# A change to a kernel

A Trainium2 kernel in raw Bass. Each change is traced through the code before it is run; then its result is given, and at the end why.

## The inputs

From the reference program:

~~~python
kernel_name = 'mk_gnn_preln_d4_gnn_r8_3bf275'
~~~

The reference program's inputs, by name, type and shape:

~~~text
x: float32 [6250, 64]
src: int32 [200000]
dst: int32 [200000]
edge_type_8: int32 [200000]
edge_weight: float32 [200000]
L0_gnn_w1: float32 [64, 64]
L0_gnn_b1: float32 [64]
L0_gnn_w2: float32 [64, 64]
L0_gnn_b2: float32 [64]
L1_gnn_W1: float32 [128, 64]
L1_gnn_b1: float32 [64]
L1_gnn_W2: float32 [64, 64]
L1_gnn_b2: float32 [64]
L2_gnn_W_self: float32 [64, 64]
L2_gnn_b_self: float32 [64]
L2_gnn_W_neigh: float32 [64, 64]
L2_gnn_b_neigh: float32 [64]
L3_gnn_basis1: float32 [4, 64, 64]
L3_gnn_comp1: float32 [8, 4]
L3_gnn_root1: float32 [64, 64]
L3_gnn_bias1: float32 [64]
L3_gnn_basis2: float32 [4, 64, 64]
L3_gnn_comp2: float32 [8, 4]
L3_gnn_root2: float32 [64, 64]
L3_gnn_bias2: float32 [64]
~~~

## The kernel

This version passes the check below. Parts that the changes do not touch are left out, as marked.

~~~python
import concourse.bass as bass
from concourse import mybir
from contextlib import ExitStack
N = 6250
E = 200000
D = 64
T = 8
NB = 4
P = 128
J = 50
NPAD = P * J
ST = 2
GH = 2
G = ST * GH
SH = P * GH
SC = ST * SH
K = 4
NI = -(-E // (SC * K))
NS = NI * K
EP = NS * SC
EH = EP // ST
NCH = NS * G
AW = D + T
JG = 10
NG = J // JG
HB = 16
NHB = NCH // HB
PEEL = 2
EPS = 1e-5
ROUND = 1.5 * 2.0 ** 23
def gnn_kernel(nc, x, src, dst, typ, wgt, dst_row, prev_row, typ_row,
               gcn_w1, gcn_b1, gcn_w2, gcn_b2,
               edge_w1, edge_b1, edge_w2, edge_b2,
               self_wT, self_b, neigh_wT, neigh_b,
               basis1, comp1, root1, bias1, basis2, comp2, root2, bias2, out):
    f32, f16, bf16, i32 = mybir.dt.float32, mybir.dt.float16, mybir.dt.bfloat16, mybir.dt.int32
    ALU = mybir.AluOpType
    ACT = mybir.ActivationFunctionType
    AX = mybir.AxisListType
    tab = nc.dram_tensor("node_table", [NPAD, D], f32).ap()
    ytab = nc.dram_tensor("typed_table", [NPAD * T, D], f32).ap()
    spread = nc.dram_tensor("spread_table", [EP + NPAD, AW], f32).ap()
    scans = nc.dram_tensor("scan_rows", [EP, D], f32).ap()
    flags_d = nc.dram_tensor("keep_and_type_rows", [2, EP], bf16).ap()
    with ExitStack() as ctx:
        def sb(name, shape, dt=f32):
            return ctx.enter_context(nc.sbuf_tensor(name, shape, dt))
        def sem(name):
            return ctx.enter_context(nc.semaphore(name))
# ... lines 50 to 67 left out
        csum = sb("csum", [P, J])
        pre = sb("pre", [P, 1])
        st = [sb(f"st{n}", [P, J]) for n in range(3)]
        end_i = sb("end_i", [P, J], i32)
        start_i = sb("start_i", [P, J], i32)
        def part(t, n, w=NCH):
            return t[:, :, :].rearrange("p j d -> p (j d)")[:, n * w:n * w + w]
# ... lines 75 to 93 left out
        com = [sb(f"com{n}", [P, T, NB]) for n in range(2)]
        idx = sb("idx", [P, K, G], i32)
        gat = sb("gat", [P, K, GH, ST, D])
        flags = sb("flags", [P, 2, K, SH], bf16)
        keep = flags[:, 0, :, :]
        typb = flags[:, 1, :, :]
        dmp = sb("dmp", [P, K, ST, GH, D])
        scn = sb("scn", [P, 2, SH])
        cross = sb("cross", [P, J])
        mid = sb("mid", [P, D])
        share = sb("share", [P, JG, D])
        crow = [sb(f"crow{n}", [P, P]) for n in range(2)]
        oh = sb("oh", [P, 2, P, HB], f16)
        ol = sb("ol", [P, 2, J, HB], f16)
        olt = sb("olt", [P, 2, J * T, G], f16)
        tsl = sb("tsl", [P, 2, JG * D])
        cuts = [K * G * AW] + [2 * G * D] * 2 + [2 * SH] * 5
        shared = sb("shared", [P, max(sum(cuts), 2 * 5 * T * D)])
        at = [sum(cuts[:n]) for n in range(len(cuts))]
        axe = shared[:, 0:cuts[0]].rearrange("p (k t g d) -> p k t g d", k=K, t=ST, g=GH)
        axf, axl = (shared[:, a:a + c].rearrange("p (b g t d) -> p b g t d", b=2, g=GH, t=ST)
                    for a, c in zip(at[1:3], cuts[1:3]))
        fil, fit, tpr, hsm, zed = (shared[:, a:a + c].rearrange("p (b n) -> p b n", b=2)
                              for a, c in zip(at[3:], cuts[3:]))
# ... lines 118 to 122 left out
        ps = ctx.enter_context(nc.psum_tensor("ps", [P, 8 * 512], f32))
        def bank(n, w=512):
            return ps[:, 512 * n:512 * n + w]
        def wide(n):
            return ps[:, 1024 * n:1024 * n + JG * D]
# ... lines 128 to 144 left out
        s_pre = sem("partition_prefix_summed")
        s_endi = sem("end_index_ready")
        s_sprd = sem("spread_rows_ready")
        s_scat = sem("spread_rows_scattered")
        s_ends = [sem(f"end_rows_gathered{g}") for g in range(NG)]
        s_idx = sem("index_slots_filled")
        s_gat = [sem(f"rows_gathered{k}") for k in range(K)]
        s_scl = sem("rows_scaled")
        s_turn = sem("rows_transposed")
        s_scan = sem("superchunks_scanned")
        s_back = sem("scans_transposed_back")
        s_evac = sem("scan_rows_evacuated")
        s_dump = [sem(f"scan_rows_dumped{k}") for k in range(K)]
        s_keep = [sem(f"keep_loaded{h}") for h in range(K // 2)]
        s_axe = [sem(f"spread_rows_loaded{h}") for h in range(K // 2)]
        s_axc = sem("spread_rows_split")
        s_cross = sem("crossing_rows_masked")
        s_crs = sem("crossing_rows_summed")
        s_mid = sem("middle_row_loaded")
        s_fil = sem("target_rows_filled")
        s_hsum = sem("edge_hidden_summed")
# ... lines 166 to 180 left out
        s_rt = sem("sqrt_done")
        s_iota = sem("first_iotas_made")
        s_cen = sem("gpsimd_chain")
        s_go = sem("gelu_done")
        s_go_pool = sem("gathers_begun")
        s_go_pe = sem("products_begun")
        s_go_sp = sem("flag_loads_begun")
        s_fin = sem("result_ready")
        s_out = sem("result_written")
        MLP = 1
        PADDED = [s for s in range(NS - K, NS) if EH + s * SH >= E]
        NPASS = 5
        idx_tab = [src_i, src_i, src_i, srct_i, srct_i]
        wgt_tab = [None, None, wgt_s, inv_s, inv_s]
        IDXF = NS + K
        ORDER_T, ORDER_M = [], []
# ... lines 197 to 214 left out
        BY_VECTOR = [key for key in ORDER_T if key[0] != "g2"]
        PLAIN = [key for key in ORDER_M if key[0] not in ("y0", "y1")]
        def product_slot(key):
            return 3 if key[0] in ("ng", "r1", "r2") else 2 + PLAIN.index(key) % 2
        def slot_read(key):
            before = [n for n, other in enumerate(PLAIN[:PLAIN.index(key)]) if product_slot(other) == product_slot(key)]
            return before[-1] + 1 if before else 0
        def features_used(c):
            if c < 2:
                return 0
            name, g = ORDER_T[c - 2]
            return ORDER_M.index(("eb" if name == "ab" else name, g)) + 1
        def plain_until(name):
            return max(n for n, key in enumerate(PLAIN) if key[0] == name) + 1
        def since(eng, semaphore, value):
            if not isinstance(value, int) or value > 0:
                eng.wait_ge(semaphore, value)
        def steps(eng, count, per, body, lag=0, tail=0):
            for i in range(PEEL):
                for k in range(per):
                    body(per * i + k, i, k, lambda n, s=per * i + k: s >= n)
            with eng.Fori(PEEL, count - tail) as i:
                for k in range(per):
                    body(i * per + k, i, k, lambda n: True)
            for i in range(count - tail, count):
                for k in range(per):
                    body(per * i + k, i, k, lambda n: True)
            for k in range(lag):
                body(per * count + k, count, k, lambda n, k=k: n > k)
        def is_at(s, unit):
            return isinstance(s, int) and s == unit
        def gathered(q, s, i, k):
            left_out = GH if NS - K + k in PADDED else 0
            return 16 * (G * (q * NI + i + 1) - left_out * (q + is_at(s, NS - K + k)))
        def lagged(i, k, lag):
            return (i if k >= lag else i - 1), (k - lag) % K
        zero_rows = EP + NPAD
        zero_per = zrow // AW * P
# ... lines 253 to 256 left out
        def _(sp):
# ... lines 258 to 265 left out
            for n, row in enumerate((keep_r, typ_r)):
                sp.dma_start(flags_d[n, :].rearrange("(p m) -> p m", p=P), row).then_inc(s_rowd, 16)
            sp.wait_ge(s_zs, 1)
            for n, (w, b) in {"g1": (gcn_w1, gcn_b1), "g2": (gcn_w2, gcn_b2),
# ... lines 270 to 274 left out
                if b is not None:
                    sp.dma_start(bias[n][:, :], b[None, :].to_broadcast([P, D])).then_inc(s_w, 16)
            for h in range(ST):
                sp.dma_start(eb2[D * h:D * h + D, :], edge_b2[:, None]).then_inc(s_w, 16)
            for n, (ba, co) in enumerate(((basis1, comp1), (basis2, comp2))):
                for h in range(2):
                    sp.dma_start(bas[n][D * h:D * h + D, :, :], ba.rearrange("b i o -> i b o")).then_inc(s_w, 16)
                sp.dma_start(com[n][:, :, :], co[None, :, :].to_broadcast([P, T, NB])).then_inc(s_w, 16)
            sp.dma_start(wgt_s[:, :], wgt).then_inc(s_w, 16)
            sp.wait_ge(s_rowd, 32)
            def table(q, rows, parts):
                for g in range(parts):
                    c = slice(g * J // parts, (g + 1) * J // parts)
                    sp.wait_ge(s_tabrdy, 1 + (q - 1) * NG + g + 1 if q else 1)
                    sp.dma_start(tab.rearrange("(p j) d -> p j d", j=J)[:, c, :], rows[:, c, :]).then_inc(s_tab, 16)
            def typed_table(m):
                rows = ytab.rearrange("(p j t) d -> p j (t d)", j=J, t=T)
                for y in range(J // 5):
                    c = 5 * y + 5
                    sp.wait_ge(s_ya, m * J + c)
                    sp.dma_start(rows[:, 5 * y:c, :], ysl[:, y % 2, :, :]).then_inc(s_yd[y % 2], 16)
            def load_flags(q, s, h):
                n_rows = 2 if q == MLP else 1
                for n in range(ST):
                    row = flags_d[0:n_rows, bass.ds(n * EH + s * SH, 2 * SH)][None, :, :].to_broadcast([D, n_rows, 2 * SH])
                    sp.dma_start(flags[D * n:D * n + D, 0:n_rows, 2 * h:2 * h + 2, :].rearrange("d r k n -> d r (k n)"),
                                 row).then_inc(s_keep[h], 16)
            def load_spread(s, h):
                for n in range(ST):
                    rows = spread[bass.ds(n * EH + s * SH, 2 * SH), :]
                    sp.dma_start(axe[:, 2 * h:2 * h + 2, n, :, :].rearrange("p k g d -> p k (g d)"),
                                 rows.rearrange("(k p g) d -> p k (g d)", k=2, g=GH)).then_inc(s_axe[h], 16)
            def edge_pass(q):
                if q == MLP:
                    sp.wait_ge(s_scat, 16 * J)
                for h in range(K // 2):
                    load_flags(q, 2 * h, h)
                    if q == MLP:
                        load_spread(2 * h, h)
                def step(s, i, k, live, more=True):
                    if live(1):
                        k1 = (k - 1) % K
                        sp.wait_ge(s_evac, q * NS + s)
                        sp.dma_start(scans.rearrange("(t e) d -> t e d", t=ST)[:, bass.ds((s - 1) * SH, SH), :]
                                     .rearrange("t (p g) d -> p t (g d)", g=GH),
                                     dmp[:, k1, :, :, :].rearrange("p t g d -> p t (g d)")).then_inc(s_dump[k1], 16)
                    if k % 2 and more:
                        sp.wait_ge(s_scan, q * NS + s + 1)
                        sp.sem_inc(s_go_sp, 1)
                        load_flags(q, s - 1 + K, k // 2)
                    if k % 2 == 0 and more and q == MLP:
                        sp.wait_ge(s_axc, s + 2)
                        load_spread(s + K, k // 2)
                steps(sp, NI - 1, K, step)
                for k in range(K + 1):
                    step(NS - K + k, NI - 1, k, lambda n: True, False)
                for k in range(K):
                    sp.wait_ge(s_dump[k], 16 * NI * (q + 1))
                sp.dma_start(mid[:, :], scans[EH - 1:EH, :].to_broadcast([P, D])).then_inc(s_mid, 16)
            table(0, ws, 1)
            edge_pass(0)
            table(1, ws, NG)
            edge_pass(1)
            table(2, hs, NG)
            edge_pass(2)
# ... lines 340 to 342 left out
            edge_pass(4)
            for g in range(NG):
                c = slice(g * JG, g * JG + JG)
                sp.wait_ge(s_fin, g + 1)
                sp.dma_start(out.rearrange("(p j) d -> p j d", j=J)[:, c, :], ws[0:N // J, c, :]).then_inc(s_out, 16)
            for h in range(K // 2):
                sp.wait_ge(s_keep[h], 32 * NI * NPASS)
            sp.wait_ge(s_out, 16 * NG)
        @block.gpsimd
        def _(pool):
            loose = {"allow_small_or_imprecise_dtypes": True}
            nc.gpsimd.iota(iota_hi[:, :, :], [[1, P], [0, HB]], base=0, channel_multiplier=0, **loose)
            nc.gpsimd.iota(iota_lo[:, :, :], [[1, J], [0, HB]], base=0, channel_multiplier=0, **loose).then_inc(s_iota, 1)
            nc.gpsimd.memset(zero[:, :], 0.0)
            for b in bd.values():
                nc.gpsimd.memset(b[:, :], 0.0)
            for w in wz:
# ... lines 360 to 369 left out
            nc.gpsimd.memset(lower[:, :], 0.0).then_inc(s_const, 1)
            pool.wait_ge(s_const, 1)
            nc.gpsimd.affine_select(out=ident[:, :], in_=ident[:, :], compare_op=ALU.not_equal, fill=1.0,
                                    base=0, pattern=[[-1, P]], channel_multiplier=1)
# ... lines 374 to 376 left out
            def follow(ins):
                passed[0] += 1
                ins.then_inc(s_cen, 1)
                pool.wait_ge(s_cen, passed[0])
            def sums(rows, result):
                w = D // 2
                while w:
                    to = ws[:, :, 0:w] if w > 1 else result.unsqueeze(2)
                    follow(nc.gpsimd.tensor_tensor(to, rows[:, :, 0:w], rows[:, :, w:2 * w], ALU.add))
                    rows, w = ws, w // 2
            pool.wait_ge(s_x, 16)
            sums(xs, st[2][:, :])
            follow(nc.gpsimd.tensor_scalar(st[2][:, :], st[2][:, :], 1.0 / D, None, ALU.mult))
# ... lines 390 to 392 left out
            sums(ws, st[0][:, :])
            nc.gpsimd.tensor_scalar(st[0][:, :], st[0][:, :], 1.0 / D, EPS, ALU.mult, ALU.add).then_inc(s_sq, 1)
            def edge_pass(q):
                table = tab if q < 3 else ytab
                if q < 3:
                    pool.wait_ge(s_tab, 16 * (1 + q * NG))
                else:
                    for y in range(2):
                        pool.wait_ge(s_yd[y], 16 * NG * (q - 2))
                def step(s, i, k, live):
                    pool.wait_ge(s_idx, q * IDXF + s + 1)
                    since(pool, s_turn, q * NS + s - (K - 1))
                    pool.sem_inc(s_go_pool, 1)
                    for g in range(G):
                        if any(is_at(s, unit) for unit in PADDED) and g % ST == ST - 1:
                            continue
                        nc.gpsimd.indirect_dma_start(gat[:, k, g // ST, g % ST, :], None, table[:, :],
                                                     bass.IndirectOffsetOnAxis(ap=idx[:, k, g:g + 1], axis=0)
                                                     ).then_inc(s_gat[k], 16)
                steps(pool, NI, K, step, tail=1)
                for k in range(K):
                    pool.wait_ge(s_dump[k], 16 * NI * (q + 1))
                if q == 0:
                    pool.wait_ge(s_endi, 1)
                for j in range(J):
                    nc.gpsimd.indirect_dma_start(es[:, j, :], None, scans[:, :],
                                                 bass.IndirectOffsetOnAxis(ap=end_i[:, j:j + 1], axis=0)
                                                 ).then_inc(s_ends[j // JG], 16)
            edge_pass(0)
            pool.wait_ge(s_zero, 16 * zero_parts)
            for j in range(J):
                if j % JG == 0:
                    pool.wait_ge(s_sprd, j // JG + 1)
                nc.gpsimd.indirect_dma_start(spread[:, :], bass.IndirectOffsetOnAxis(ap=start_i[:, j:j + 1], axis=0),
                                             ax[:, j, :], None).then_inc(s_scat, 16)
            for q in range(1, NPASS):
                edge_pass(q)
        @block.scalar
        def _(act):
            act.wait_ge(s_zs, 1)
            act.wait_ge(s_edge, 16)
            act.wait_ge(s_x, 16)
            for z in range(zero_parts):
                r = min(zero_per, zero_rows - z * zero_per)
# ... lines 437 to 439 left out
            def root(c=slice(0, J)):
                roots[0] += 1
                act.wait_ge(s_sq, roots[0])
                nc.scalar.activation(st[1][:, c], st[0][:, c], ACT.Sqrt).then_inc(s_rt, 1)
            def keep_transposed(name, g):
                c = ORDER_T.index((name, g))
                act.wait_ge(s_lt, c + 1)
                since(act, s_lm, features_used(c))
                nc.scalar.copy(tsl[:, c % 2, :], wide(c % 2)).then_inc(s_lc, 1)
            def typed(m, g, some=range(JG)):
                for j in range(g * JG + some[0], g * JG + some[-1] + 1):
                    act.wait_ge(s_ym, m * J + j + 1)
                    y = j // 5
                    since(act, s_yd[y % 2], 16 * (m * NG + y // 2))
                    nc.scalar.copy(ysl[:, y % 2, j % 5, :], bank(4 + j % 2)).then_inc(s_ya, 1)
            def group(g):
                return slice(g * JG, g * JG + JG)
            def edge_pass(q):
                lag = 3 if q == MLP else 1
                def step(s, i, k, live):
                    b = k % 2
                    if q == MLP and live(0):
                        act.wait_ge(s_axe[k // 2], 32 * (i + 1))
                        since(act, s_turn, q * NS + s - 1)
                        for to, first in ((axf, 0), (axl, T)):
                            last = nc.scalar.copy(to[:, b, :, :, :].rearrange("p g t d -> p t g d"),
                                                  axe[:, k, :, :, first:first + D])
                        last.then_inc(s_axc, 1)
                    if q == MLP and live(1):
                        act.wait_ge(s_hsum, s)
                        nc.scalar.activation(hsm[:, 1 - b, :], hsm[:, 1 - b, :], ACT.Relu).then_inc(s_relu, 1)
                    if q == MLP and live(2):
                        act.wait_ge(s_mlp, s - 1)
                        since(act, s_scan, q * NS + s - 3)
                        nc.scalar.activation(zed[:, b, :], bank(6, SH), ACT.Relu,
                                             bias=eb2[:, 0:1]).then_inc(s_zed, 1)
                        act.wait_ge(s_wsum, s - 1)
                        nc.scalar.copy(inv_s[:, bass.ds((s - 2) * G, G)], bank(7, G)).then_inc(s_wev, 1)
                    if live(lag):
                        i1, k1 = lagged(i, k, lag)
                        act.wait_ge(s_back, q * NS + s - lag + 1)
                        since(act, s_dump[k1], 16 * (q * NI + i1))
                        nc.scalar.copy(dmp[:, k1, :, :, :],
                                       bank(2 + k1 % 2, G * D).rearrange("p (g t d) -> p t g d", g=GH, t=ST)
                                       ).then_inc(s_evac, 1)
                steps(act, NI, K, step, lag)
            root()
            root()
            act.wait_ge(s_w, 16 * n_w)
            edge_pass(0)
            root()
            for t in range(NG + 2):
# ... lines 492 to 497 left out
                if t < NG:
                    act.wait_ge(s_le, PLAIN.index(("g1", t)) + 1)
                    nc.scalar.activation(hs[:, group(t), :], hs[:, group(t), :], ACT.Gelu).then_inc(s_go, 1)
                if 0 <= t - 1 < NG:
# ... lines 502 to 527 left out
            edge_pass(4)
            act.wait_ge(s_zero, 16 * zero_parts)
        @block.vector
        def _(dve):
            v = nc.vector
            chained, roots = [0], [0]
            def link(ins):
                chained[0] += 1
                ins.then_inc(s_v, 1)
                dve.wait_ge(s_v, chained[0])
            def root_input(made):
                made.then_inc(s_sq, 1)
            def rsqrt(result, c=slice(0, J)):
                roots[0] += 1
                dve.wait_ge(s_rt, roots[0])
                link(v.reciprocal(result, st[1][:, c]))
            def cols(a, w=J):
                return a.unsqueeze(2).to_broadcast([P, w, D])
            def rows(a, n=J):
                return a[:, :].unsqueeze(1).to_broadcast([P, n, D])
            def group(g):
                return slice(g * JG, g * JG + JG)
            def centre(c):
                link(v.tensor_reduce(out=st[0][:, c], in_=xs[:, c, :], axis=AX.X, op=ALU.add))
                link(v.tensor_scalar(st[2][:, c], st[0][:, c], 1.0 / D, None, ALU.mult))
                link(v.tensor_tensor(hs[:, c, :], xs[:, c, :], cols(st[2][:, c], JG), ALU.subtract))
                link(v.tensor_tensor(ws[:, c, :], hs[:, c, :], hs[:, c, :], ALU.mult))
                link(v.tensor_reduce(out=st[0][:, c], in_=ws[:, c, :], axis=AX.X, op=ALU.add))
                root_input(v.tensor_scalar(st[0][:, c], st[0][:, c], 1.0 / D, EPS, ALU.mult, ALU.add))
            def norm(c):
                rsqrt(st[2][:, c], c)
                return v.scalar_tensor_tensor(out=hs[:, c, :], in0=hs[:, c, :], scalar=0.0,
                                              in1=cols(st[2][:, c], JG), op0=ALU.max, op1=ALU.mult)
            def product(name, g, write):
                key = (name, g)
                dve.wait_ge(s_lm, ORDER_M.index(key) + 1)
                write(group(g), wide(product_slot(key)).rearrange("p (j d) -> p j d", d=D)).then_inc(s_le, 1)
            def products(name, write):
                for g in range(NG):
                    product(name, g, write)
                dve.wait_ge(s_le, plain_until(name))
            def end_rows(q, g):
                c = group(g)
                dve.wait_ge(s_mid, 16 * (q + 1))
                link(v.tensor_tensor(share[:, :, :], rows(mid, JG), cols(cross[:, c], JG), ALU.mult))
                dve.wait_ge(s_ends[g], 16 * JG * (q + 1))
                link(v.tensor_tensor(es[:, c, :], es[:, c, :], share[:, :, :], ALU.max if q == MLP else ALU.add))
            def split(f, q, r):
                link(v.tensor_scalar(q, f, 1.0 / J, -(J - 1) / (2.0 * J), ALU.mult, ALU.add))
                link(v.tensor_scalar(q, q, ROUND, None, ALU.add))
                link(v.tensor_scalar(q, q, ROUND, None, ALU.subtract))
                link(v.scalar_tensor_tensor(out=r, in0=q, scalar=-float(J), in1=f, op0=ALU.mult, op1=ALU.add))
# ... lines 580 to 583 left out
            dve.wait_ge(s_iota, 1)
            def count_sources(s, i, k, live):
                b = k % 2
                since(dve, s_hist, s - 1)
                for rows_, ids, vals, w in ((oh[:, b, :, :], iota_hi, hi_s, P), (ol[:, b, :, :], iota_lo, lo_s, J)):
                    last = v.tensor_tensor(rows_, ids[:, :, :],
                                           vals[:, bass.ds(s * HB, HB)].unsqueeze(1).to_broadcast([P, w, HB]),
                                           ALU.is_equal)
                last.then_inc(s_oh, 1)
                if is_at(s, PEEL * 2 - 1):
                    dve.wait_ge(s_row, 80)
                    v.tensor_tensor(keep_r, row_d.bitcast(i32), row_p.bitcast(i32), ALU.is_equal)
                    v.tensor_copy(typ_r, row_t.bitcast(i32)).then_inc(s_flag, 1)
# ... lines 597 to 602 left out
            v.scalar_tensor_tensor(out=ws[:, :, :], in0=hs[:, :, :], scalar=0.0, in1=cols(odeg[:, :]),
                                   op0=ALU.max, op1=ALU.mult).then_inc(s_tabrdy, 1)
            def fill_index(q):
                v.tensor_copy(idx[:, :, :].rearrange("p k g -> p (k g)"), idx_tab[q][:, 0:K * G]).then_inc(s_idx, K)
# ... lines 607 to 634 left out
            def edge_pass(q):
                scale = wgt_tab[q]
                link(v.memset(scn[:, 1, SH - 1:SH], 0.0))
                if q == MLP:
                    dve.wait_ge(s_crs, 1)
                    v.tensor_copy(fil[:, 1, SH - 1:SH], bank(6, 1))
                    link(v.tensor_copy(fit[:, 1, SH - 1:SH], ps[:, 512 * 6 + 1:512 * 6 + 2]))
                def step(s, i, k, live):
                    b = k % 2
                    if live(0):
                        dve.wait_ge(s_gat[k], gathered(q, s, i, k))
                        v.tensor_copy(idx[:, k, :], idx_tab[q][:, bass.ds((s + K) * G, G)]).then_inc(s_idx, 1)
                        if scale is not None:
                            rows4 = gat[:, k, :, :, :].rearrange("p g t d -> p (g t) d")
                            v.tensor_tensor(rows4, rows4,
                                            scale[:, bass.ds(s * G, G)].unsqueeze(2).to_broadcast([P, G, D]),
                                            ALU.mult).then_inc(s_scl, 1)
                    if q == 0 and live(0):
                        since(dve, s_cc, s - 1)
                        v.tensor_tensor(oh[:, b, :, 0:G], iota_hi[:, :, 0:G],
                                        hi_s[:, bass.ds(s * G, G)].unsqueeze(1).to_broadcast([P, P, G]),
                                        ALU.is_equal)
                        v.tensor_tensor(olt[:, b, :, :], iota_lt[:, :, :],
                                        lo_s[:, bass.ds(s * G, G)].unsqueeze(1).to_broadcast([P, J * T, G]),
                                        ALU.is_equal).then_inc(s_coh, 1)
                    if q == MLP and live(0):
                        dve.wait_ge(s_turn, q * NS + s + 1)
                        dve.wait_ge(s_keep[k // 2], 32 * (q * NI + i + 1))
                        since(dve, s_fil, s)
                        v.tensor_tensor_scan(fil[:, b, :], keep[:, k, :], bank(4 + b, SH),
                                             fil[:, 1 - b, SH - 1:SH], ALU.mult, ALU.add)
                        v.tensor_tensor_scan(fit[:, b, :], keep[:, k, :], bank(4 + b)[:, SH:2 * SH],
                                             fit[:, 1 - b, SH - 1:SH], ALU.mult, ALU.add).then_inc(s_fil, 1)
                        dve.wait_ge(s_fil, s + 1)
                        since(dve, s_mlp, s - 1)
                        v.tensor_tensor(hsm[:, b, :], bank(b, SH), fil[:, b, :], ALU.add).then_inc(s_hsum, 1)
                        since(dve, s_wsum, s - 1)
                        v.scalar_tensor_tensor(out=tpr[:, b, :], in0=typb[:, k, :], scalar=typc[:, 0:1],
                                               in1=fit[:, b, :], op0=ALU.is_equal, op1=ALU.mult
                                               ).then_inc(s_tpr, 1)
                    if live(1):
                        i1, k1 = lagged(i, k, 1)
                        if q == MLP:
                            dve.wait_ge(s_zed, s)
                            values, op = zed[:, 1 - b, :], ALU.max
                        else:
                            dve.wait_ge(s_turn, q * NS + s)
                            dve.wait_ge(s_keep[k1 // 2], 32 * (q * NI + i1 + 1))
                            values, op = bank(1 - b, SH), ALU.add
                        since(dve, s_scan, q * NS + s - 1)
                        since(dve, s_back, q * NS + s - 2)
                        v.tensor_tensor_scan(scn[:, 1 - b, :], keep[:, k1, :], values,
                                             scn[:, b, SH - 1:SH], ALU.mult, op).then_inc(s_scan, 1)
                steps(dve, NI, K, step, 1, tail=1)
            edge_pass(0)
            dve.wait_ge(s_cc, NS)
            link(v.tensor_copy(cnt[:, :, :].rearrange("p j t -> p (j t)"), bank(4, J * T)))
            link(v.tensor_reduce(out=deg[:, :], in_=cnt[:, :, :], axis=AX.X, op=ALU.add))
            v.tensor_tensor_scan(csum[:, :], ones[:, :], deg[:, :], 0.0, ALU.mult, ALU.add).then_inc(s_tot, 1)
            link(v.tensor_scalar(dmask[:, :], deg[:, :], 1.0, None, ALU.min))
            dve.wait_ge(s_pre, 1)
            link(v.tensor_copy(pre[:, :], bank(6, 1)))
            link(v.tensor_scalar(csum[:, :], csum[:, :], pre[:, 0:1], None, ALU.add))
            v.tensor_scalar(end_i[:, :], csum[:, :], -1.0, 0.0, ALU.add, ALU.max).then_inc(s_endi, 1)
            link(v.tensor_tensor(st[2][:, :], csum[:, :], deg[:, :], ALU.subtract))
            link(v.tensor_tensor(st[2][:, :], st[2][:, :], nid[:, :], ALU.subtract))
            link(v.tensor_tensor(st[2][:, :], st[2][:, :], dmask[:, :], ALU.mult))
            link(v.tensor_tensor(start_i[:, :], st[2][:, :], nid[:, :], ALU.add))
            link(v.tensor_tensor(cross[:, :], csum[:, :], deg[:, :], ALU.subtract))
            link(v.tensor_scalar(cross[:, :], cross[:, :], float(EH), None, ALU.is_lt))
            link(v.scalar_tensor_tensor(out=cross[:, :], in0=csum[:, :], scalar=float(EH), in1=cross[:, :],
                                        op0=ALU.is_gt, op1=ALU.mult))
            root_input(v.tensor_scalar(st[0][:, :], deg[:, :], 1.0, None, ALU.max))
            rsqrt(gcnf[:, :])
            link(v.tensor_tensor(gcnf[:, :], gcnf[:, :], dmask[:, :], ALU.mult))
            link(v.reciprocal(meanf[:, :], st[0][:, :]))
            link(v.tensor_tensor(meanf[:, :], meanf[:, :], dmask[:, :], ALU.mult))
            link(v.tensor_scalar(cnt[:, :, :], cnt[:, :, :], 1.0, None, ALU.max))
# ... lines 713 to 773 left out
            for t in range(NG):
# ... lines 775 to 777 left out
                link(v.tensor_tensor(es[:, c, :], es[:, c, :], rs[:, c, :], ALU.add))
                v.tensor_scalar(hs[:, c, :], es[:, c, :], 0.0, None, ALU.max).then_inc(s_lin, 1)
            fill_index(4)
            dve.wait_ge(s_lin, BY_VECTOR.index(("r2", 0)))
# ... lines 782 to 791 left out
        def _(pe):
            pe.wait_ge(s_const, 2)
            def count_sources(s, i, k, live):
                b = k % 2
                pe.wait_ge(s_oh, s + 1)
                for c in range(HB):
                    last = nc.tensor.matmul(bank(0, J), oh[:, b, :, c], ol[:, b, :, c],
                                            start=is_at(s, 0) and c == 0,
                                            stop=is_at(s, NHB - 1) and c == HB - 1)
                last.then_inc(s_hist, 1)
            steps(pe, NHB // 2, 2, count_sources, tail=1)
            def turn(name, g, rows):
                key = (name, g)
                c = ORDER_T.index(key)
# ... lines 806 to 814 left out
                last.then_inc(s_lt, 1)
            def multiply(name, g, features=None):
                key = (name, g)
                c = ORDER_T.index((features or name, g))
                pe.wait_ge(s_lc, c + 1)
                since(pe, s_le, slot_read(key))
                for q in range(JG // 2):
                    last = nc.tensor.matmul(wide(product_slot(key))[:, q * P:q * P + P],
                                            tsl[:, c % 2, q * P:q * P + P], bd[name][:, :], start=True, stop=True)
                last.then_inc(s_lm, 1)
            def products(name, rows):
                turn(name, 0, rows)
                for g in range(NG):
                    if g + 1 < NG:
                        turn(name, g + 1, rows)
                    multiply(name, g)
            def typed(m, g):
                c = ORDER_T.index((f"y{m}", g))
                pe.wait_ge(s_lc, c + 1)
                for j in range(g * JG, g * JG + JG):
                    since(pe, s_ya, m * J + j - 1)
                    q = (j - g * JG) // 2
                    last = nc.tensor.matmul(bank(4 + j % 2), tsl[:, c % 2, q * P:q * P + P],
                                            wz[m][:, j % 2, :], start=True, stop=True)
                    last.then_inc(s_ym, 1)
                pe.wait_ge(s_ym, m * J + g * JG + JG)
                pe.sem_inc(s_lm, 1)
            def edge_pass(q):
                mlp = q == MLP
                lag = 2 if mlp else 1
                scaled = sum(w is not None for w in wgt_tab[:q])
                def by_edge(a, g):
                    return a.rearrange("d (p g) -> d g p", g=GH)[:, g, :]
                def step(s, i, k, live):
                    b = k % 2
                    if live(0):
                        if wgt_tab[q] is not None:
                            pe.wait_ge(s_scl, scaled * NS + s + 1)
                        else:
                            pe.wait_ge(s_gat[k], gathered(q, s, i, k))
                        if mlp:
                            since(pe, s_hsum, s - 1)
                        else:
                            since(pe, s_scan, q * NS + s - 1)
                        pe.sem_inc(s_go_pe, 1)
                        for g in range(GH):
                            last = nc.tensor.transpose(by_edge(bank(b, SH), g),
                                                       gat[:, k, g, :, :].rearrange("p t d -> p (t d)"), ident[:, :])
                        if mlp:
                            pe.wait_ge(s_axc, s + 1)
                            since(pe, s_tpr, s - 1)
                            pe.sem_inc(s_go_pe, 1)
                            for to, rows in ((bank(4 + b, SH), axf), (bank(4 + b)[:, SH:2 * SH], axl)):
                                for g in range(GH):
                                    last = nc.tensor.transpose(by_edge(to, g), rows[:, b, g, :, :].rearrange("p t d -> p (t d)"),
                                                               ident[:, :])
                        last.then_inc(s_turn, 1)
                    if q == 0 and live(0):
                        pe.wait_ge(s_coh, s + 1)
                        for g in range(G):
                            last = nc.tensor.matmul(bank(4, J * T), oh[:, b, :, g], olt[:, b, :, g],
                                                    start=is_at(s, 0) and g == 0,
                                                    stop=is_at(s, NS - 1) and g == G - 1)
                        last.then_inc(s_cc, 1)
                    if mlp and live(1):
                        pe.wait_ge(s_relu, s)
                        since(pe, s_zed, s - 1)
                        pe.sem_inc(s_go_pe, 1)
                        nc.tensor.matmul(bank(6, SH), bd["w2"][:, :], hsm[:, 1 - b, :],
                                         start=True, stop=True).then_inc(s_mlp, 1)
                        pe.wait_ge(s_tpr, s)
                        since(pe, s_wev, s - 1)
                        for g in range(GH):
                            last = nc.tensor.matmul(bank(7)[:, ST * g:ST * g + ST], by_edge(tpr[:, 1 - b, :], g),
                                                    pair[:, :], start=True, stop=True)
                        last.then_inc(s_wsum, 1)
                    if live(lag):
                        b1 = (k - lag) % 2
                        pe.wait_ge(s_scan, q * NS + s - lag + 1)
                        since(pe, s_evac, q * NS + s - lag - 1)
                        pe.sem_inc(s_go_pe, 1)
                        for g in range(GH):
                            last = nc.tensor.transpose(bank(2 + b1)[:, g * P:g * P + P],
                                                       by_edge(scn[:, b1, :], g), ident[:, :])
                        last.then_inc(s_back, 1)
                steps(pe, NI, K, step, lag, tail=1)
            edge_pass(0)
            pe.wait_ge(s_tot, 1)
            nc.tensor.matmul(bank(6, 1), lower[:, :], csum[:, J - 1:J], start=True, stop=True).then_inc(s_pre, 1)
            for t in range(NG + 2):
                if t < NG:
# ... lines 906 to 946 left out
def kernel(**inputs):
# ... lines 948 to 951 left out
    a = {k: _np.asarray(v) for k, v in inputs.items()}
    def pad(row, value):
        return _np.concatenate([row, _np.full(EP - E, value, row.dtype)])
    def by_superchunk(row):
        return _np.ascontiguousarray(row.reshape(ST, NS, P, GH).transpose(2, 1, 3, 0).reshape(P, NCH))
    dst = pad(a["dst"], NPAD - 1)
    src = pad(a["src"], NPAD - 1)
    typ = pad(a["edge_type_8"], 0)
    before = _np.concatenate([_np.full(1, -1, dst.dtype), dst[:-1]])
# ... lines 961 to 974 left out
    for name, value in data:
        arrays[f"in_{name}"] = _np.ascontiguousarray(value)
        args.append(nc.dram_tensor(f"in_{name}", value.shape, _mybir.dt.from_np(value.dtype), kind="ExternalInput").ap())
    out = nc.dram_tensor("out_0", (N, D), _mybir.dt.float32, kind="ExternalOutput").ap()
# ... lines 979 to 982 left out
~~~

## The check

Each version is built for the chip and then run in the instruction-level simulator with its race detector on. The run must end, and the outputs must be finite and agree with the reference within bounds. A version can fail by a data race, a semaphore race, a deadlock, NaN or inf, wrong values, a read of memory that it has not written, or a refusal by the build. The simulator fills memory that was never written with NaN and refuses most reads of bytes that still belong to an earlier tile.

## Change 1, to the kernel above

~~~diff
--- before.py
+++ after.py
@@ -28,6 +28,7 @@
 PEEL = 2
 EPS = 1e-5
 ROUND = 1.5 * 2.0 ** 23
+MIDROW = (EH - SH * 2) * ST + (P - 1) * 2 * G + G + GH - 1
 def gnn_kernel(nc, x, src, dst, typ, wgt, dst_row, prev_row, typ_row,
                gcn_w1, gcn_b1, gcn_w2, gcn_b2,
                edge_w1, edge_b1, edge_w2, edge_b2,
@@ -97,8 +98,13 @@
         flags = sb("flags", [P, 2, K, SH], bf16)
         keep = flags[:, 0, :, :]
         typb = flags[:, 1, :, :]
+        keep8 = flags[:, :, :, :].rearrange("p r k n -> p (r k) n")
         dmp = sb("dmp", [P, K, ST, GH, D])
         scn = sb("scn", [P, 2, SH])
+        row_h = sb("row_half", [P, J])
+        row_u = sb("row_edge", [P, J])
+        row_q = sb("row_pair", [P, J])
+        row_k = sb("row_superchunk", [P, J])
         cross = sb("cross", [P, J])
         mid = sb("mid", [P, D])
         share = sb("share", [P, JG, D])
@@ -154,7 +160,7 @@
         s_scan = sem("superchunks_scanned")
         s_back = sem("scans_transposed_back")
         s_evac = sem("scan_rows_evacuated")
-        s_dump = [sem(f"scan_rows_dumped{k}") for k in range(K)]
+        s_dump = [sem(f"scan_rows_dumped{h}") for h in range(K // 2)]
         s_keep = [sem(f"keep_loaded{h}") for h in range(K // 2)]
         s_axe = [sem(f"spread_rows_loaded{h}") for h in range(K // 2)]
         s_axc = sem("spread_rows_split")
@@ -184,7 +190,6 @@
         s_go = sem("gelu_done")
         s_go_pool = sem("gathers_begun")
         s_go_pe = sem("products_begun")
-        s_go_sp = sem("flag_loads_begun")
         s_fin = sem("result_ready")
         s_out = sem("result_written")
         MLP = 1
@@ -241,6 +246,23 @@
                     body(per * i + k, i, k, lambda n: True)
             for k in range(lag):
                 body(per * count + k, count, k, lambda n, k=k: n > k)
+        def eights(eng, body, lag=0, tail=0):
+            def unit(c, n, live):
+                body(c * 2 * K + n, c * 2 + n // K, n % K, live, c, n)
+            for c in range(PEEL // 2):
+                for n in range(2 * K):
+                    unit(c, n, lambda m, s=c * 2 * K + n: s >= m)
+            with eng.Fori(PEEL // 2, NI // 2 - tail) as c:
+                for n in range(2 * K):
+                    unit(c, n, lambda m: True)
+            for c in range(NI // 2 - tail, NI // 2):
+                for n in range(2 * K):
+                    unit(c, n, lambda m: True)
+            for n in range(lag):
+                unit(NI // 2, n, lambda m, n=n: n > m)
+        def flags_loaded(q, h, i):
+            before = q * (NI // 2) + (NI // 2 if q > MLP else 0)
+            return 32 * (before + i)
         def is_at(s, unit):
             return isinstance(s, int) and s == unit
         def gathered(q, s, i, k):
@@ -293,44 +315,57 @@
                     c = 5 * y + 5
                     sp.wait_ge(s_ya, m * J + c)
                     sp.dma_start(rows[:, 5 * y:c, :], ysl[:, y % 2, :, :]).then_inc(s_yd[y % 2], 16)
-            def load_flags(q, s, h):
-                n_rows = 2 if q == MLP else 1
+            def load_flags(s, h, n_rows, w):
+                slots = keep8[:, K * h:K * h + K, :] if n_rows == 1 else flags[:, :, 2 * h:2 * h + 2, :]
                 for n in range(ST):
-                    row = flags_d[0:n_rows, bass.ds(n * EH + s * SH, 2 * SH)][None, :, :].to_broadcast([D, n_rows, 2 * SH])
-                    sp.dma_start(flags[D * n:D * n + D, 0:n_rows, 2 * h:2 * h + 2, :].rearrange("d r k n -> d r (k n)"),
-                                 row).then_inc(s_keep[h], 16)
+                    row = flags_d[0:n_rows, bass.ds(n * EH + s * SH, w * SH)][None, :, :].to_broadcast([D, n_rows, w * SH])
+                    if n_rows == 1:
+                        to = slots[D * n:D * n + D, :, :].rearrange("d k n -> d (k n)").unsqueeze(1)
+                    else:
+                        to = slots[D * n:D * n + D, :, :, :].rearrange("d r k n -> d r (k n)")
+                    sp.dma_start(to, row).then_inc(s_keep[h], 16)
             def load_spread(s, h):
-                for n in range(ST):
-                    rows = spread[bass.ds(n * EH + s * SH, 2 * SH), :]
-                    sp.dma_start(axe[:, 2 * h:2 * h + 2, n, :, :].rearrange("p k g d -> p k (g d)"),
-                                 rows.rearrange("(k p g) d -> p k (g d)", k=2, g=GH)).then_inc(s_axe[h], 16)
+                sp.dma_start(axe[:, 2 * h:2 * h + 2, :, :, :].rearrange("p k t g d -> p (k t g d)"),
+                             spread[bass.ds(s * SC, 2 * SC), :].rearrange("(p r) d -> p (r d)", p=P)
+                             ).then_inc(s_axe[h], 16)
+            def dump(q, s, h):
+                sp.wait_ge(s_evac, q * NS + s)
+                sp.dma_start(scans[bass.ds((s - 2) * SC, 2 * SC), :].rearrange("(p r) d -> p (r d)", p=P),
+                             dmp[:, 2 * h:2 * h + 2, :, :, :].rearrange("p k t g d -> p (k t g d)")
+                             ).then_inc(s_dump[h], 16)
             def edge_pass(q):
                 if q == MLP:
                     sp.wait_ge(s_scat, 16 * J)
-                for h in range(K // 2):
-                    load_flags(q, 2 * h, h)
+                for h in range(2):
                     if q == MLP:
+                        load_flags(2 * h, h, 2, 2)
                         load_spread(2 * h, h)
-                def step(s, i, k, live, more=True):
-                    if live(1):
-                        k1 = (k - 1) % K
-                        sp.wait_ge(s_evac, q * NS + s)
-                        sp.dma_start(scans.rearrange("(t e) d -> t e d", t=ST)[:, bass.ds((s - 1) * SH, SH), :]
-                                     .rearrange("t (p g) d -> p t (g d)", g=GH),
-                                     dmp[:, k1, :, :, :].rearrange("p t g d -> p t (g d)")).then_inc(s_dump[k1], 16)
+                    else:
+                        load_flags(K * h, h, 1, K)
+                def mlp_step(s, i, k, live, more=True):
+                    if k % 2 == 0 and live(2):
+                        dump(q, s, (k // 2 + 1) % 2)
                     if k % 2 and more:
                         sp.wait_ge(s_scan, q * NS + s + 1)
-                        sp.sem_inc(s_go_sp, 1)
-                        load_flags(q, s - 1 + K, k // 2)
-                    if k % 2 == 0 and more and q == MLP:
+                        load_flags(s - 1 + K, k // 2, 2, 2)
+                    if k % 2 == 0 and more:
                         sp.wait_ge(s_axc, s + 2)
                         load_spread(s + K, k // 2)
-                steps(sp, NI - 1, K, step)
-                for k in range(K + 1):
-                    step(NS - K + k, NI - 1, k, lambda n: True, False)
-                for k in range(K):
-                    sp.wait_ge(s_dump[k], 16 * NI * (q + 1))
-                sp.dma_start(mid[:, :], scans[EH - 1:EH, :].to_broadcast([P, D])).then_inc(s_mid, 16)
+                def step(s, i, k, live, c, n):
+                    if n % K == 0 and live(K) and not (isinstance(s, int) and s + K >= NS):
+                        sp.wait_ge(s_scan, q * NS + s)
+                        load_flags(s + K, 1 - n // K, 1, K)
+                    if n % 2 == 0 and live(2):
+                        dump(q, s, (k // 2 + 1) % 2)
+                if q == MLP:
+                    steps(sp, NI - 1, K, mlp_step)
+                    for k in range(K + 1):
+                        mlp_step(NS - K + k, NI - 1, k, lambda n: True, False)
+                else:
+                    eights(sp, step, 1, 1)
+                for h in range(2):
+                    sp.wait_ge(s_dump[h], 16 * NI * (q + 1))
+                sp.dma_start(mid[:, :], scans[MIDROW:MIDROW + 1, :].to_broadcast([P, D])).then_inc(s_mid, 16)
             table(0, ws, 1)
             edge_pass(0)
             table(1, ws, NG)
@@ -346,7 +381,7 @@
                 sp.wait_ge(s_fin, g + 1)
                 sp.dma_start(out.rearrange("(p j) d -> p j d", j=J)[:, c, :], ws[0:N // J, c, :]).then_inc(s_out, 16)
             for h in range(K // 2):
-                sp.wait_ge(s_keep[h], 32 * NI * NPASS)
+                sp.wait_ge(s_keep[h], flags_loaded(NPASS, h, 0))
             sp.wait_ge(s_out, 16 * NG)
         @block.gpsimd
         def _(pool):
@@ -410,8 +445,8 @@
                                                      bass.IndirectOffsetOnAxis(ap=idx[:, k, g:g + 1], axis=0)
                                                      ).then_inc(s_gat[k], 16)
                 steps(pool, NI, K, step, tail=1)
-                for k in range(K):
-                    pool.wait_ge(s_dump[k], 16 * NI * (q + 1))
+                for h in range(K // 2):
+                    pool.wait_ge(s_dump[h], 16 * NI * (q + 1))
                 if q == 0:
                     pool.wait_ge(s_endi, 1)
                 for j in range(J):
@@ -459,7 +494,7 @@
                 def step(s, i, k, live):
                     b = k % 2
                     if q == MLP and live(0):
-                        act.wait_ge(s_axe[k // 2], 32 * (i + 1))
+                        act.wait_ge(s_axe[k // 2], 16 * (i + 1))
                         since(act, s_turn, q * NS + s - 1)
                         for to, first in ((axf, 0), (axl, T)):
                             last = nc.scalar.copy(to[:, b, :, :, :].rearrange("p g t d -> p t g d"),
@@ -478,7 +513,7 @@
                     if live(lag):
                         i1, k1 = lagged(i, k, lag)
                         act.wait_ge(s_back, q * NS + s - lag + 1)
-                        since(act, s_dump[k1], 16 * (q * NI + i1))
+                        since(act, s_dump[k1 // 2], 16 * (q * NI + i1))
                         nc.scalar.copy(dmp[:, k1, :, :, :],
                                        bank(2 + k1 % 2, G * D).rearrange("p (g t d) -> p t g d", g=GH, t=ST)
                                        ).then_inc(s_evac, 1)
@@ -639,7 +674,7 @@
                     dve.wait_ge(s_crs, 1)
                     v.tensor_copy(fil[:, 1, SH - 1:SH], bank(6, 1))
                     link(v.tensor_copy(fit[:, 1, SH - 1:SH], ps[:, 512 * 6 + 1:512 * 6 + 2]))
-                def step(s, i, k, live):
+                def step(s, i, k, live, c=None, n=None):
                     b = k % 2
                     if live(0):
                         dve.wait_ge(s_gat[k], gathered(q, s, i, k))
@@ -659,7 +694,7 @@
                                         ALU.is_equal).then_inc(s_coh, 1)
                     if q == MLP and live(0):
                         dve.wait_ge(s_turn, q * NS + s + 1)
-                        dve.wait_ge(s_keep[k // 2], 32 * (q * NI + i + 1))
+                        dve.wait_ge(s_keep[k // 2], flags_loaded(q, k // 2, i + 1))
                         since(dve, s_fil, s)
                         v.tensor_tensor_scan(fil[:, b, :], keep[:, k, :], bank(4 + b, SH),
                                              fil[:, 1 - b, SH - 1:SH], ALU.mult, ALU.add)
@@ -676,16 +711,20 @@
                         i1, k1 = lagged(i, k, 1)
                         if q == MLP:
                             dve.wait_ge(s_zed, s)
-                            values, op = zed[:, 1 - b, :], ALU.max
+                            values, kept, op = zed[:, 1 - b, :], keep[:, k1, :], ALU.max
                         else:
                             dve.wait_ge(s_turn, q * NS + s)
-                            dve.wait_ge(s_keep[k1 // 2], 32 * (q * NI + i1 + 1))
-                            values, op = bank(1 - b, SH), ALU.add
+                            n1 = (n - 1) % (2 * K)
+                            dve.wait_ge(s_keep[n1 // K], flags_loaded(q, n1 // K, c + 1 if n else c))
+                            values, kept, op = bank(1 - b, SH), keep8[:, n1, :], ALU.add
                         since(dve, s_scan, q * NS + s - 1)
                         since(dve, s_back, q * NS + s - 2)
-                        v.tensor_tensor_scan(scn[:, 1 - b, :], keep[:, k1, :], values,
+                        v.tensor_tensor_scan(scn[:, 1 - b, :], kept, values,
                                              scn[:, b, SH - 1:SH], ALU.mult, op).then_inc(s_scan, 1)
-                steps(dve, NI, K, step, 1, tail=1)
+                if q == MLP:
+                    steps(dve, NI, K, step, 1, tail=1)
+                else:
+                    eights(dve, step, 1, tail=1)
             edge_pass(0)
             dve.wait_ge(s_cc, NS)
             link(v.tensor_copy(cnt[:, :, :].rearrange("p j t -> p (j t)"), bank(4, J * T)))
@@ -695,8 +734,34 @@
             dve.wait_ge(s_pre, 1)
             link(v.tensor_copy(pre[:, :], bank(6, 1)))
             link(v.tensor_scalar(csum[:, :], csum[:, :], pre[:, 0:1], None, ALU.add))
-            v.tensor_scalar(end_i[:, :], csum[:, :], -1.0, 0.0, ALU.add, ALU.max).then_inc(s_endi, 1)
+            def whole(result, scale, step):
+                link(v.tensor_scalar(result, result, scale, -(step - 1) / (2.0 * step), ALU.mult, ALU.add))
+                link(v.tensor_scalar(result, result, ROUND, None, ALU.add))
+                link(v.tensor_scalar(result, result, ROUND, None, ALU.subtract))
+            def row_of(result, e):
+                link(v.tensor_scalar(row_h[:, :], e, float(EH), None, ALU.is_ge))
+                link(v.scalar_tensor_tensor(out=row_u[:, :], in0=row_h[:, :], scalar=-float(EH), in1=e,
+                                            op0=ALU.mult, op1=ALU.add))
+                link(v.tensor_copy(row_q[:, :], row_u[:, :]))
+                whole(row_q[:, :], 1.0 / (2 * SH), 2 * SH)
+                link(v.scalar_tensor_tensor(out=row_u[:, :], in0=row_q[:, :], scalar=-2.0 * SH, in1=row_u[:, :],
+                                            op0=ALU.mult, op1=ALU.add))
+                link(v.tensor_scalar(row_k[:, :], row_u[:, :], float(SH), None, ALU.is_ge))
+                link(v.scalar_tensor_tensor(out=row_u[:, :], in0=row_k[:, :], scalar=-float(SH), in1=row_u[:, :],
+                                            op0=ALU.mult, op1=ALU.add))
+                link(v.scalar_tensor_tensor(out=row_h[:, :], in0=row_h[:, :], scalar=float(GH), in1=row_u[:, :],
+                                            op0=ALU.mult, op1=ALU.add))
+                link(v.scalar_tensor_tensor(out=row_h[:, :], in0=row_k[:, :], scalar=float(G), in1=row_h[:, :],
+                                            op0=ALU.mult, op1=ALU.add))
+                link(v.scalar_tensor_tensor(out=row_h[:, :], in0=row_q[:, :], scalar=2.0 * SC, in1=row_h[:, :],
+                                            op0=ALU.mult, op1=ALU.add))
+                whole(row_u[:, :], 1.0 / GH, GH)
+                return v.scalar_tensor_tensor(out=result, in0=row_u[:, :], scalar=float(2 * G - GH), in1=row_h[:, :],
+                                              op0=ALU.mult, op1=ALU.add)
+            link(v.tensor_scalar(st[2][:, :], csum[:, :], -1.0, 0.0, ALU.add, ALU.max))
+            row_of(end_i[:, :], st[2][:, :]).then_inc(s_endi, 1)
             link(v.tensor_tensor(st[2][:, :], csum[:, :], deg[:, :], ALU.subtract))
+            link(row_of(st[2][:, :], st[2][:, :]))
             link(v.tensor_tensor(st[2][:, :], st[2][:, :], nid[:, :], ALU.subtract))
             link(v.tensor_tensor(st[2][:, :], st[2][:, :], dmask[:, :], ALU.mult))
             link(v.tensor_tensor(start_i[:, :], st[2][:, :], nid[:, :], ALU.add))
~~~

### Trace

1. The hunks in diff order.
 - `MIDROW`: new row index for edge EH-1 in `scans`.
 - `keep8`: an eight-slot view of `flags`. `row_h`, `row_u`, `row_q`, `row_k`: four [P, J] buffers.
 - `s_dump`: one semaphore per half instead of per slot. `s_go_sp`: removed with its increment.
 - `eights` and `flags_loaded`: a loop of eight units per trip, and the new count for `s_keep`.
 - SP: `load_flags` of width w, `load_spread` as one DMA, `dump` of two superchunks, `mlp_step` and `step`, the mid load.
 - SP tail, pool and ACT: waits on `s_keep`, `s_dump` and `s_axe` changed.
 - DVE: `step` takes `c` and `n`, `kept` comes from `keep8`, and the non-MLP passes run under `eights`.
 - DVE after pass 0: `whole` and `row_of` map edge numbers to the new rows for `end_i` and `start_i`.

2. Constants. SH=256, SC=512, G=4, NI=ceil(200000/2048)=98, NS=392, EP=200704, EH=100352. So NI//2=49, and a non-MLP pass has 49 trips of eight units.

3. Does the new row layout agree with its index? `dump` writes 1024 rows as `(p r) d` with r=8, from `dmp[:, 2h:2h+2]` laid out k,t,g,d. Row = 1024·pair + 8p + 4k + 2t + g. Edge EH-1 has t=0, pair 195, k=1, p=127, g=1. `(EH - SH * 2) * ST` = 199680, plus 1016 + 4 + 1, is exactly that row. `MIDROW` closes.

4. Does `row_of` compute the same row? h = e≥EH; u = e-h·EH; q = floor(u/512); k = (u≥256); u then runs 0..255 and equals 2p+g. `row_h` = 2h+u+4k+1024q, and the last operation adds 6·floor(u/2), giving 8p+g+2h+4k+1024q. In `whole`, r/512-511/1024 stays between -0.4991 and 0.4991, so rounding gives the floor. For GH=2 the values are -0.25 and +0.25. In `row_of(st[2], st[2])`, `e` is read only in the first operations and `result` is written last. All four `row_*` buffers are written before they are read. Closed.

5. `load_spread`: 8 rows of 72 are 576 elements, equal to 2·2·2·72 in `axe`. One DMA gives 16, and ACT waits `16 * (i + 1)`. The last load is at s=386 for 390, ending at row EP, inside the table. Closed.

6. MLP dumps. `steps(sp, NI - 1, K, mlp_step)` covers s=0..387, and the five extra calls cover 388..392. Dumps occur at s=2, 4, ..., 392: 196 pairs, 98 per half, matching `16 * NI * (q + 1)`. The half `(k // 2 + 1) % 2` at k=0 is 1, holding slots 2 and 3 of superchunks s-2 and s-1. ACT refills a slot only after `s_dump[k1 // 2]` reaches `16 * (q * NI + i1)`, so no dump is overwritten in flight. The wait `s_evac >= q*NS+s` is the former one on even steps only. Closed.

7. Flag slots in a non-MLP pass. Initially slots 0..3 and 4..7 are loaded. At s=4 (n=4) SP waits `s_scan >= 4` and loads units 8..11 into half 0, after scans 0..3. At s=8 it loads 12..15 into half 1 after scans 4..7. At s=384 it loads 388..391. At s=388 the test `s + K >= NS` stops it. Each half gets 49 loads of 32. DVE at n=0 uses slot 7 with count `c`, and otherwise `c + 1`. Middle trip c=20, n=3: slot 2, half 0, 21 loads. The counts agree. The Trainium skill's DMA page says that DMAs in flight on one semaphore may fill each other's count; here the wait takes both DMAs of a load, and the next load of that half is ordered behind the scans that waited. Closed.

8. `flags_loaded` across passes: 0 for q=0, 49 for q=1, 196 for q=2 (MLP uses 98 loads per half, plus q·49=98, plus 49 more). Before pass 2 the loads are 49+98=147, and q=2 gives 2·49+49=147, so the 196 just written is wrong and 147 stands. The count closes.

9. Trip shape of `eights`. For SP and DVE: c=0 peeled, `Fori(1, 48)`, c=48 peeled, then one lag unit. Units s=0..391 are covered once each. At unit s DVE's `live(1)` block scans unit s-1, so s=391 scans unit 390. Unit 391 depends entirely on the lag unit at s=392.

10. What is `live` in the lag unit? `steps` uses `lambda n, k=k: n > k`: the argument exceeds the index. `eights` has:
 `for n in range(lag): unit(NI // 2, n, lambda m, n=n: n > m)`.
 Here `m` is the argument and `n` the unit's index, so the test is index > argument. With lag=1, n=0: `live(1)` is 0>1, False; `live(2)` is 0>2, False; `live(0)` is False. Could `unit` swap the roles? It passes `live` straight to `body`, and `step` calls `live(1)` or `live(2)` with the lag number. Nothing swaps them. The lag unit emits nothing on either engine.

11. Consequence on DVE in pass 0. Scans for units 0..390 are issued, so `s_scan` stops at 391. PE still runs the old `steps(pe, NI, K, step, lag, tail=1)` with lag=1, whose lambda is correct. At s=392, `live(1)` is True and PE waits `s_scan >= 0 + 392 - 1 + 1 = 392`. No printed later increment before DVE depends on PE supplies it: DVE goes on to `dve.wait_ge(s_pre, 1)`, and `s_pre` comes from the PE matmul after `edge_pass(0)`, which PE cannot reach.

12. Consequence on SP. The pair at 390 would be dumped at s=392 under `live(2)`, which is False. `s_dump[1]` receives 97 dumps, 1552, and SP then waits `s_dump[1] >= 1568`. Pool waits the same value, and ACT waits `s_back >= 392`, which PE never posts. All five engines stop in pass 0 or right after it.

13. Remaining places. The four `row_*` buffers add 800 bytes per partition, small. `s_go_sp` has no wait in the printed lines. New operands are fp32 or int32 in SBUF on VectorE and keep ordinary forms. In `row_of(end_i)`, the unlinked last operation reads `row_u` and `row_h`; the linked `tensor_tensor` after it follows it on VectorE's strict FIFO, before `row_h` is rewritten.

14. Weighing. The layout, index arithmetic and semaphore counts hold. The inverted comparison in the lag unit of `eights` drops the last scan and last dump on every schedule, in the first pass, before any `row_of` result could be used. The waits on `s_scan` 392 and `s_dump[1]` 1568 cannot be met. The forecast is a hang at the end of pass 0.

Verdict before the run: it deadlocks (chance of passing: 3 in 100).

### Result

The version deadlocked.

~~~text
DeadlockException: Deadlock detected!
simulate(): machine quiescent with 17 timeline(s) still parked — deadlock:
  core 0 I-1033: parked on SemWait { wait: SyncWait { sync_type: semaphore, id: 137, ant_name: Some("scan_rows_dumped1"), wait_mode: sem_ge_imm, wait_value: Some(1568), wait_reg: None }, receive_overhead_ns: 8 }
  core 0 I-201: parked on SemWait { wait: SyncWait { sync_type: semaphore, id: 137, ant_name: Some("scan_rows_dumped1"), wait_mode: sem_ge_imm, wait_value: Some(1568), wait_reg: None }, receive_overhead_ns: 0 }
  core 0 I-3085: parked on SemWait { wait: SyncWait { sync_type: semaphore, id: 134, ant_name: Some("scans_transposed_back"), wait_mode: sem_ge_imm, wait_value: Some(392), wait_reg: None }, receive_overhead_ns: 4 }
  core 0 I-4491: parked on SemWait { wait: SyncWait { sync_type: semaphore, id: 117, ant_name: Some("partition_prefix_summed"), wait_mode: sem_ge_imm, wait_value: Some(1), wait_reg: None }, receive_overhead_ns: 7 }
[cut]
~~~

## Trying a fix

Step 10 found it: the lag lambda of `eights` tests `n > m`. `scan_rows_dumped1` stays at 97·16 = 1552 below 1568, and `scans_transposed_back` misses 392 because scan 391 is never issued; `partition_prefix_summed` then never rises. The test has to be `m > n`, as in `steps`.

~~~diff
--- before.py
+++ after.py
@@ -260,5 +260,5 @@
                     unit(c, n, lambda m: True)
             for n in range(lag):
-                unit(NI // 2, n, lambda m, n=n: n > m)
+                unit(NI // 2, n, lambda m, n=n: m > n)
         def flags_loaded(q, h, i):
             before = q * (NI // 2) + (NI // 2 if q > MLP else 0)
~~~

In the lag unit `live(1)` and `live(2)` become true and `live(0)` stays false, so DVE scans unit 391 with slot 7 and count 49, and SP makes dump 98 of half 1. `live(K)` also turns true, but `s + K >= NS` stops a flag load there. The remaining risk lies in what the hang hid: the `row_of` results, the MLP pass and the flag counts of later passes. Recounted, 147 and 294 loads agree, so a pass is likely. Chance of passing: 85 in 100.

The patched version passed the check.

The patched version passed, which confirms the cause and shows the layout, index arithmetic and flag counts good enough for the check in all five passes; it was not run on a chip. The patch cures the fault: it issues the missing scan and dump, adds no wait and gives up no part of the change. The count 49 in the forecast is the loads of half 1 in pass 0. No other printed lag loop has the slip.

## Why change 1 failed

The rule comes from the code: a trailing unit has to run each block that does an earlier unit's work and whose lag exceeds the unit's index, so that the counts end where the other engines wait. The old `lambda n, k=k: n > k` has the same form but takes the lag as `n`, which protected the passing kernel. A chip would hang too (not run): the Trainium skill's hang page names unsatisfiable semaphore waits as a cause.

The trace in hindsight. The forecast was right, and by the real cause. Step 10 decided it by evaluating the lag unit's lambda with its real arguments, and steps 11 and 12 predicted the blocked waits that the message prints. Step 8 first gave 196 for q=2 and itself replaced it with 147, which recounts as 2·49+49. Step 13 is too broad in its operand types: `kept` now comes from the new view `keep8`, which is bf16, as `keep` was; this has no part in the hang. The pass of the patched version supports the layout, `row_of` and flag counts of steps 3 to 8 in the simulator.

To carry over. When a change adds or rewrites a loop helper with trailing units, evaluate the epilogue's live test with the actual lag and index, then compare each final semaphore count with the last values that the other engines wait for.
